# A change to a kernel

A Trainium2 kernel in raw Bass. Each change is traced through the code before it is run; then its result is given, and at the end why.

## The inputs

From the reference program:

~~~python
kernel_name = 'mk_xattn_ffn_d2_seqx_r4_b39f3d'
~~~

The reference program's inputs, by name, type and shape:

~~~text
x: float32 [4, 512, 512]
ctx_2048: float32 [4, 512, 512]
L0_ffn_Wr: float32 [512, 8]
L0_ffn_br: float32 [8]
L0_ffn_W1: float32 [512, 2048]
L0_ffn_b1: float32 [2048]
L0_ffn_W2: float32 [2048, 512]
L0_ffn_b2: float32 [512]
L0_ffn_A1: float32 [8, 16, 512]
L0_ffn_B1: float32 [8, 2048, 16]
L0_ffn_A2: float32 [8, 16, 2048]
L0_ffn_B2: float32 [8, 512, 16]
L1_xattn_Wq: float32 [512, 512]
L1_xattn_bq: float32 [512]
L1_xattn_Wkv: float32 [512, 1024]
L1_xattn_bkv: float32 [1024]
L1_xattn_Wp: float32 [512, 512]
L1_xattn_bp: float32 [512]
L1_ffn_w1: float32 [2048, 512]
L1_ffn_g1: float32 [512]
L1_ffn_w2: float32 [512, 2048]
L1_ffn_g2: float32 [2048]
~~~

## The kernel

This version passes the check below. Parts that the changes do not touch are left out, as marked.

~~~python
from contextlib import ExitStack
# ... lines 2 to 7 stand in the diff
ALU = mybir.AluOpType
ACT = mybir.ActivationFunctionType
AX = mybir.AxisListType.X
RMAX = bass.bass_isa.ReduceOp.max
RADD = bass.bass_isa.ReduceOp.add
P = 128
T = 2048
D = 512
F = 2048
NB = 4
KB = D // P
FB = F // P
TT = T // P
JT = D // P
E = 8
# ... lines 23 to 27 left out
LORA_SCALE = 2.0
# ... lines 29 to 37 left out
class Steps:
    def __init__(self, eng, sem, start=0, apart=None):
        self.eng, self.sem, self.start, self.n, self.apart = eng, sem, start, 0, apart
    def did(self, ins):
        ins.then_inc(self.sem, 1)
        self.n += 1
    def settle(self):
        self.eng.wait_ge(self.sem, self.start + self.n)
    def settle_apart(self):
        self.settle()
        self.eng.sem_inc(self.apart, 1)
    def then(self, ins):
        self.did(ins)
        self.settle()
def bcast(ap, n):
    return ap.unsqueeze(2).to_broadcast([ap.shape[0], ap.shape[1], n])
def blocks(ap, b):
    return ap.rearrange("p (a b) -> p a b", b=b)
def row(ap1, n):
# ... lines 57 to 69 stand in the diff
        def _(pool):
            pool.memset(c["ones"][:, :], 1.0).then_inc(sems["const"], 1)
            pool.memset(c["power"][:, :], -0.5).then_inc(sems["const"], 1)
            pool.wait_ge(sems["const"], 2)
            pool.affine_select(out=c["ident"][:, :], in_=c["ones"][:, :], compare_op=ALU.is_equal, fill=0.0,
                               base=0, pattern=[[-1, P]], channel_multiplier=1).then_inc(sems["const"], 1)
            pool.iota(c["expert"][:, :].rearrange("p (e r) -> p e r", e=E), [[1, E], [0, R]], base=0,
                      channel_multiplier=0, allow_small_or_imprecise_dtypes=True).then_inc(sems["const"], 1)
        @block.vector
        def _(dve):
            dve.wait_ge(sems["const"], 3)
            dve.tensor_copy(c["identb"][:, :], c["ident"][:, :])
def build_cross_quant(nc, c, a, x_in, ctxT, x1_d):
    with ExitStack() as ctx:
        m = Memory(nc, ctx)
        X = m.sb("a_x", [P, JT, D])
        CT = m.sb("a_ctxT", [P, KB, D])
        WV = m.sb("a_wsplit", [P, KB * D])
        Z = m.sb("a_z", [P, JT * D])
# ... lines 89 to 93 left out
        stats = m.sb("a_stats", [P, JT, 6])
        mv = m.sb("a_mv", [P, JT, 2])
        ve = m.sb("a_ve", [P, JT])
        rstd = m.sb("a_rstd", [P, JT])
# ... lines 98 to 105 left out
        ACC = m.ps("a_acc", [P, JT, D])
        x_in_s, ctx_in_s, out_s = m.sem("a_x_in"), m.sem("a_ctx_in"), m.sem("a_x1_out")
        ve_s, rstd_s, aw_s, awr_s = m.sem("a_ve_ready"), m.sem("a_rstd_ready"), m.sem("a_aw_ready"), m.sem("a_awr_ready")
        xq_s, wq_s, tp_s, xqt_s = m.sem("a_xq_ready"), m.sem("a_wq_ready"), m.sem("a_transposed"), m.sem("a_xqT_ready")
        acc_s, x1_s, v_s = m.sem("a_acc_ready"), m.sem("a_x1_ready"), m.sem("a_vector_steps")
        DVE_STEPS = 27
# ... lines 112 to 114 left out
        with nc.Block() as block:
            @block.sync
            def _(sp):
                with sp.Fori(0, NB) as n:
                    sp.wait_ge(x1_s, n + 1)
                    sp.wait_ge(out_s, n * 16 + 16)
                    sp.dma_start(X[:, :, :], x_in[bass.ds(n * D, D), :].rearrange("(j p) k -> p j k", p=P)).then_inc(x_in_s, 16)
                    sp.dma_start(CT[:, :, :], ctxT[:, bass.ds(n * D, D)].rearrange("(k p) n -> p k n", p=P)).then_inc(ctx_in_s, 16)
            @block.scalar
            def _(act):
                act.sem_inc(x1_s, 1)
                act.sem_inc(out_s, 16)
                with act.Fori(0, NB) as n:
                    act.dma_start(WM[:, 0, :], a["w1T"][bass.ds(n * P, P), :]).then_inc(wabs_in, 16)
                    act.dma_start(WM[:, 1, :].rearrange("p (f n) -> p f n", f=4), a["w2T"][bass.ds(n * 4 * P, 4 * P), :].rearrange("(f p) n -> p f n", p=P)).then_inc(wabs_in, 16)
# ... lines 130 to 140 left out
            def _(pool):
                with pool.Fori(0, NB) as n:
                    pool.wait_ge(aw_s, n + 1)
                    pool.sem_inc(c["apart_pool"], 1)
                    pool.partition_all_reduce(awr[:, :], aw[:, :], P, RMAX).then_inc(awr_s, 1)
                    pool.wait_ge(ve_s, n + 1)
                    pool.tensor_tensor(rstd[:, :], ve[:, :], c["power"][:, 0:JT], ALU.pow).then_inc(rstd_s, 1)
            @block.vector
            def _(dve):
                with dve.Fori(0, NB) as n:
                    st = Steps(dve, v_s, n * DVE_STEPS, c["apart_dve"])
                    dve.wait_ge(ctx_in_s, n * 16 + 16)
                    dve.tensor_reduce(aw[:, :], CTb, AX, ALU.max, apply_absolute_value=True).then_inc(aw_s, 1)
                    dve.wait_ge(x_in_s, n * 16 + 16)
# ... lines 155 to 160 left out
                    dve.tensor_scalar(ve[:, :], mv[:, :, 1], LN_EPS, None, ALU.add).then_inc(ve_s, 1)
# ... lines 162 to 171 left out
                    dve.wait_ge(rstd_s, n + 1)
# ... lines 173 to 186 left out
                    dve.wait_ge(acc_s, n + 1)
                    dve.tensor_tensor(X[:, :, :], X[:, :, :], ACC[:, :, :], ALU.add).then_inc(x1_s, 1)
                    assert st.n == DVE_STEPS, st.n
            @block.tensor
            def _(pe):
                with pe.Fori(0, NB) as n:
                    pe.wait_ge(xq_s, n + 1)
                    for k in range(KB):
                        for j in range(JT):
                            last = pe.transpose(TP[:, k, j * P:(j + 1) * P], Z[:, j * D + k * P:j * D + (k + 1) * P],
                                                c["ident"][:, :])
                        last.then_inc(tp_s, 1)
                    pe.wait_ge(wq_s, n + 1)
                    pe.wait_ge(xqt_s, n * KB + KB)
                    for j in range(JT):
                        for k in range(KB):
# ... lines 203 to 228 stand in the diff
        top = m.sb("b_top", [P, JT, 8])
        topi = m.sb("b_topi", [P, JT, 8], U32)
        topf = m.sb("b_topf", [P, JT, 8])
        s4 = m.sb("b_small", [P, 4, JT])
# ... lines 233 to 317 stand in the diff
                    dve.wait_ge(ex_s, n + 1)
                    st.then(dve.tensor_reduce(rsum, ex[:, :, :], AX, ALU.add))
                    st.then(dve.reciprocal(rsum, rsum))
                    st.did(dve.tensor_tensor(pr[:, :, :], ex[:, :, :], bcast(rsum, E), ALU.mult))
                    st.settle_apart()
                    for j in range(JT):
                        st.did(dve.max(top[:, j, :], pr[:, j, :]))
                    st.settle_apart()
                    for j in range(JT):
                        st.did(dve.max_index(topi[:, j, :], top[:, j, :], pr[:, j, :]))
                    st.settle()
                    st.did(dve.tensor_copy(topf[:, :, :], topi[:, :, :]))
                    st.did(dve.tensor_tensor(wsum, top[:, :, 0], top[:, :, 1], ALU.add))
                    st.then(dve.reciprocal(ratio, top[:, :, 0]))
                    st.then(dve.tensor_tensor(ratio, ratio, top[:, :, 1], ALU.mult))
                    for j in range(JT):
                        for k in range(2):
                            dve.tensor_scalar(MK[:, k, j, :], c["expert"][:, :], topf[:, j, k:k + 1], None,
                                              ALU.is_equal).then_inc(mk_s, 1)
# ... lines 337 to 368 stand in the diff
                        st.did(dve.scalar_tensor_tensor(X[:, j, :], ACC[:, j, :], top[:, j, 0:1], X[:, j, :],
# ... lines 370 to 426 stand in the diff
        WQ = m.sb("c_wq", [P, KB, D])
        WK = m.sb("c_wk", [P, KB, D])
        WVV = m.sb("c_wv", [P, KB, D])
        BQ = m.sb("c_bq", [P, D])
        BK = m.sb("c_bk", [P, D])
        BV = m.sb("c_bv", [P, KB])
        CTV = m.sb("c_ctx", [P, NB, KB, D])
# ... lines 434 to 438 left out
        X = m.sb("c_x", [P, 2, D])
        Z = m.sb("c_z", [P, D])
        ZT = m.sb("c_zT", [P, KB, P])
        CT = m.sb("c_ctx_tile", [P, 2, KB, P])
        stats = m.sb("c_stats", [P, 6])
        mv = m.sb("c_mv", [P, 2])
        ve = m.sb("c_ve", [P, 1])
        rstd = m.sb("c_rstd", [P, 1])
# ... lines 447 to 457 left out
        wv_in, w_in = m.sem("c_wv_in"), m.sem("c_w_in")
        cv_in = [m.sem("c_ctx_in_%d" % n) for n in range(NB)]
        x_in, ct_in, vo_s = ([m.sem("c_" + k + p) for p in ("_even", "_odd")] for k in ("x_in", "ctx_tile_in", "v_out"))
        pv_s, vt_s, vtb_s, vtr_s, vi_s = (m.sem("c_v_" + k) for k in ("product", "added", "steps", "transposed", "copied"))
        ve_s, rstd_s, z_s, zp_s, zt_s, pq_s = (m.sem("c_" + k) for k in ("ve_ready", "rstd_ready", "z_ready", "z_transposed", "zT_ready", "qk_product"))
        qf_s, qi_s, qtr_s, qit_s, sk_s, skp_s, out_s = (m.sem("c_" + k) for k in ("qk_added", "qk_steps", "qk_transposed", "qkT_ready", "sk_ready", "sk_transposed", "out"))
        v_s, v2_s = m.sem("c_vector_steps"), m.sem("c_vector_steps_v")
# ... lines 465 to 474 left out
        with nc.Block() as block:
            @block.sync
            def _(sp):
                def load_x(t, par):
                    sp.dma_start(X[:, par, :], x2_d[bass.ds(t * P, P), :]).then_inc(x_in[par], 16)
                def load_ctx(t, par):
                    sp.dma_start(CT[:, par, :, :], a["ctxT"][:, bass.ds(t * P, P)].rearrange("(k p) n -> p k n", p=P)).then_inc(ct_in[par], 16)
# ... lines 482 to 495 left out
                        sp.sem_inc(c["apart_sp"], 1)
                        load_x(i * 2 + par, par)
                        sp.wait_ge(pq_s, i * 2 + (par - 1))
                        sp.sem_inc(c["apart_sp"], 1)
# ... lines 500 to 504 left out
                    pool.tensor_tensor(rstd[:, :], ve[:, :], c["power"][:, 0:1], ALU.pow).then_inc(rstd_s, 1)
# ... lines 506 to 509 left out
                def body(i, par, half, norm, product, quant):
                    t = i + 2
                    if norm:
                        act.wait_ge(zp_s, t + 1)
                        if type(i) is not int or i > -2:
                            act.wait_ge(pq_s, t)
                        act.copy(ZT[:, :, :], blocks(PZ[:, :], P)).then_inc(zt_s, 1)
                    if quant:
                        if par == 0:
                            act.wait_ge(out_s, half * 48 + 48)
                        here = slice(par * P, (par + 1) * P)
                        for n, k in enumerate((1, 0)):
                            act.wait_ge(qtr_s, i * 2 + (n + 3))
                            act.copy(QIT[:, k, :, here], blocks(PTR[:, k, 0:256].bitcast(BF16), P)).then_inc(qit_s, 1)
                        act.wait_ge(skp_s, i + 2)
                        act.copy(SKT[:, here], PSK[:, :]).then_inc(qit_s, 1)
                        if par == 1:
                            act.wait_ge(qit_s, i * 3 + 6)
                            for to, of in ((s["qT"], QIT[:, 0, :, :]), (s["kT"], QIT[:, 1, :, :])):
                                act.dma_start(to[:, :, bass.ds(half * 2 * P, 2 * P)].rearrange("g p t -> p g t"), of).then_inc(out_s, 16)
                            act.dma_start(s["skT"][:, bass.ds(half * 2 * P, 2 * P)], SKT[:, :]).then_inc(out_s, 16)
# ... lines 531 to 555 left out
                    st = Steps(dve, v_s, at, c["apart_dve"])
# ... lines 557 to 559 left out
                        dve.sem_inc(c["apart_dve"], 1)
# ... lines 561 to 660 left out
def build_attention(nc, c, a, s):
# ... lines 662 to 667 left out
    with ExitStack() as ctx:
# ... lines 669 to 699 left out
        sc_s, mx_s, nb_s, exp_s = m.sem("d_scores_ready"), m.sem("d_scaled"), m.sem("d_bias_ready"), m.sem("d_exp_done")
        tr_s, eva_s, evd_s, av_s, o_s, v_s = (m.sem("d_" + k) for k in ("transposed", "copied_by_scalar", "copied_by_vector", "av_done", "o_ready", "vector_steps"))
        with nc.Block() as block:
            def steps(eng, body):
                for g in range(G):
                    for par in range(2):
                        body(g * TT + par, g * TT // 2, par, par, g)
                    with eng.Fori(1, TT // 2 - 1) as i:
                        for par in range(2):
                            body(i * 2 + (g * TT + par), i + g * TT // 2, i * 2 + par, par, g)
                    for par in range(2):
                        body(g * TT + TT - 2 + par, g * TT // 2 + TT // 2 - 1, TT - 2 + par, par, g)
# ... lines 712 to 717 left out
            def first(w):
# ... lines 719 to 729 left out
                    sp.sem_inc(c["apart_sp"], 1)
# ... lines 731 to 748 left out
                        sp.sem_inc(c["apart_sp"], 1)
# ... lines 750 to 809 left out
                def body(w, half, n, par, g):
                    for j in range(HG):
                        exp(w, n, par, g, j)
                        for u in ON_ACT:
                            if (u // 2 + 1) % HG == j and not (j == 0 and first(w)):
                                copy_out(w - 1 if j == 0 else w, u)
# ... lines 816 to 829 left out
                    dve.sem_inc(c["apart_dve"], 1)
# ... lines 831 to 869 left out
                def body(w, half, n, par, g):
                    st = Steps(dve, v_s, w * VS + FIRST)
                    n1, g1 = ahead(n, g, 1)
                    def between(u):
                        if u == 2 and not first(w):
                            output(w - 1, half - 1 + par, 1 - par, st)
                        if u == U:
                            inverse_sums(w, par, st)
                        for v in ON_DVE:
                            if u == v + 2 or (u == U and v + 2 > U):
                                copy_out(w, v)
                    if g1 is not None:
                        scale_tile(w + 1, n1, g1, st, between)
                        st.settle()
                        assert st.n == VS, st.n
                    else:
                        for u in range(U + 1):
                            between(u)
                        output(w, half, par, st)
# ... lines 889 to 935 left out
                def body(w, half, n, par, g):
                    for j in range(HG):
                        transposes(w, 2 * j)
                        transposes(w, 2 * j + 1)
                        k = 1 + (j + 1) // HG
                        _, gk = ahead(n, g, k)
                        for h in range(2):
                            if gk is not None:
                                scores(w + k, half + (par + k) // 2, (par + k) % 2, gk, (2 * j + 2) % U + h)
                            if j >= 1:
                                products(w, 2 * j - 2 + h, g, par)
                            elif not first(w):
                                products(w - 1, U - 2 + h, before(n, g)[1], 1 - par)
# ... lines 949 to 951 left out
def build_output_and_bitlinear(nc, c, a, s, x2_d, out):
    with ExitStack() as ctx:
# ... lines 954 to 959 left out
        X = m.sb("e_x", [P, TT, D])
# ... lines 961 to 963 left out
        stats = m.sb("e_stats", [P, 6])
        mv = m.sb("e_mv", [P, 2])
        ve = m.sb("e_ve", [P, 2])
# ... lines 967 to 983 left out
        PH = m.ps("e_ph", [P, F])
# ... lines 985 to 991 left out
        ve_s, rp_s, m1_s, al_s = (m.sem("e_" + k) for k in ("variance_ready", "power_ready", "largest_ready", "alpha_ready"))
        vh_s, rph_s, m2_s, al3_s = (m.sem("e_" + k) for k in ("hidden_square_ready", "hidden_power_ready", "hidden_largest_ready", "out_factor_ready"))
        xi_s, xp_s, xt_s, h_s, relu_s, sq_s, hg_s, rr_s = (m.sem("e_" + k) for k in (
            "x_steps_ready", "x_transposed", "xT_ready", "h_ready", "relu_ready", "h_squared", "hg_ready", "h_fourth_summed"))
        yi_s, yp_s, yt_s, py_s, y_s = (m.sem("e_" + k) for k in ("h_steps_ready", "h_transposed", "hT_ready", "py_ready", "y_ready"))
        v_s, p_s = m.sem("e_vector_steps"), m.sem("e_pool_steps")
# ... lines 998 to 1008 left out
        with nc.Block() as block:
            @block.sync
            def _(sp):
                sp.dma_start(BP[:, :], row(a["bp"], D)).then_inc(bp_in, 16)
                def load(t, par, half):
                    if type(t) is not int or t > 1:
                        sp.wait_ge(otp_s, t - 1)
                        sp.sem_inc(c["apart_sp"], 1)
                        sp.wait_ge(x_in[par], half * 16)
                        sp.sem_inc(c["apart_sp"], 1)
                    sp.dma_start(OA[:, par, :], s["o"][bass.ds(t * P, P), :]).then_inc(o_in[par], 16)
                    sp.dma_start(X[:, bass.ds(t, 1), :].rearrange("p o n -> p (o n)"), x2_d[bass.ds(t * P, P), :]).then_inc(x_in[par], 16)
                def store(t):
                    sp.wait_ge(y_s, t + 1)
                    sp.sem_inc(c["apart_sp"], 1)
# ... lines 1024 to 1051 left out
                        pool.tensor_tensor(rp[:, 1:2], ve[:, 1:2], c["power"][:, 0:1], ALU.pow).then_inc(rph_s, 1)
# ... lines 1053 to 1056 left out
                        pool.tensor_tensor(rp[:, 0:1], ve[:, 0:1], c["power"][:, 0:1], ALU.pow).then_inc(rp_s, 1)
# ... lines 1058 to 1108 left out
                    st = Steps(dve, v_s, at, c["apart_dve"])
# ... lines 1110 to 1115 left out
                            dve.sem_inc(c["apart_dve"], 1)
# ... lines 1117 to 1147 left out
                        dve.sem_inc(c["apart_dve"], 1)
# ... lines 1149 to 1173 left out
            def _(pe):
                def body(i, par, half, project, hidden, output):
# ... lines 1176 to 1191 left out
                    if hidden:
                        pe.wait_ge(xt_s, i + 1)
                        pe.wait_ge(relu_s, i * 2 + 2)
                        for q in range(F // 512):
# ... lines 1196 to 1198 left out
                            if q % 2 == 1:
                                last.then_inc(h_s, 1)
# ... lines 1201 to 1207 left out
                    if output:
                        if type(i) is not int or i > 1:
                            pe.wait_ge(y_s, i - 1)
                        for f in range(FB):
                            last = pe.matmul(PY[:, :], YIT[:, f, :], W2I[:, f, :], start=(f == 0), stop=(f == FB - 1))
# ... lines 1213 to 1221 left out
def build_program(nc, a, scratch, out, only=None):
    with ExitStack() as ctx:
        m = Memory(nc, ctx)
        c = {"ones": m.sb("ones", [P, P]), "ident": m.sb("ident", [P, P]), "identb": m.sb("identb", [P, P], BF16),
             "expert": m.sb("expert", [P, P]), "power": m.sb("power", [P, 16]),
# ... lines 1227 to 1233 stand in the diff
            build_cross_quant(nc, c, a, a["x"], a["ctxT"], scratch["x1"])
        if only is None or "B" in only:
            build_experts(nc, c, a, scratch["x1"], scratch["x2"])
        if only is None or "C" in only:
            build_projections(nc, c, a, scratch, scratch["x2"])
        c["wp"] = m.sb("wp_scaled", [P, KB, D])
        c["w1i"] = m.sb("w1_steps", [P, KB, F], BF16)
        c["w2i"] = m.sb("w2_steps", [P, FB, D], BF16)
        if only is None or "D" in only:
            build_attention(nc, c, a, scratch)
        if only is None or "E" in only:
# ... lines 1245 to 1277 left out
~~~

## The check

Each version is built for the chip and then run in the instruction-level simulator with its race detector on. The run must end, and the outputs must be finite and agree with the reference within bounds. A version can fail by a data race, a semaphore race, a deadlock, NaN or inf, wrong values, a read of memory that it has not written, or a refusal by the build. The simulator fills memory that was never written with NaN and refuses most reads of bytes that still belong to an earlier tile.

## Change 1, to the kernel above

~~~diff
--- before.py
+++ after.py
@@ -2,6 +2,7 @@
 import concourse.bass as bass
 from concourse import mybir
 F32 = mybir.dt.float32
+F32R = mybir.dt.float32r
 BF16 = mybir.dt.bfloat16
 U16 = mybir.dt.uint16
 U32 = mybir.dt.uint32
@@ -57,13 +58,16 @@
     return ap1.rearrange("(o n) -> o n", o=1).to_broadcast([P, n])
 class Memory:
     def __init__(self, nc, ctx):
-        self.nc, self.ctx = nc, ctx
+        self.nc, self.ctx, self.sems = nc, ctx, []
     def sb(self, name, shape, dt=F32):
         return self.ctx.enter_context(self.nc.sbuf_tensor(name, shape, dt))
     def ps(self, name, shape, dt=F32):
         return self.ctx.enter_context(self.nc.psum_tensor(name, shape, dt))
     def sem(self, name):
-        return self.ctx.enter_context(self.nc.semaphore(name))
+        self.sems.append(self.nc.alloc_semaphore(name))
+        return self.sems[-1]
+    def free_sems(self):
+        self.nc.clear_and_free_semaphores(self.sems)
 def build_constants(nc, sems, c):
     with nc.Block() as block:
         @block.gpsimd
@@ -203,26 +207,33 @@
                             last = pe.matmul(ACC[:, j, :], XQT[:, k, j * P:(j + 1) * P], CT[:, k, :],
                                              start=(k == 0), stop=(k == KB - 1))
                     last.then_inc(acc_s, 1)
+        m.free_sems()
 def build_experts(nc, c, a, x1_d, x2_d):
     with ExitStack() as ctx:
         m = Memory(nc, ctx)
         W1 = m.sb("b_w1", [P, KB, F])
         W2 = m.sb("b_w2", [P, FB, D])
-        A1T = m.sb("b_a1T", [P, KB, P])
         B1 = m.sb("b_b1cat", [P, F])
         A2T = m.sb("b_a2T", [P, FB, P])
-        B2 = m.sb("b_b2cat", [P, D])
-        WR = m.sb("b_wr", [P, KB, E])
+        W1S = m.sb("b_w1_split", [P, 2, 2, KB, P])
+        B1S = m.sb("b_b1_split", [P, 2, 2, P])
+        W2S = m.sb("b_w2_split", [P, 2, 2, D])
+        A2S = m.sb("b_a2_split", [P, 2, 2, P])
+        A1S = m.sb("b_a1_split", [P, 2, KB, P])
+        B2S = m.sb("b_b2_split", [P, 2, D])
+        WRS = m.sb("b_wr_split", [P, 2, KB * E])
         BR = m.sb("b_br", [P, E])
         BIAS1 = m.sb("b_bias1", [P, FB])
         BIAS2 = m.sb("b_bias2", [P, D])
         X = m.sb("b_x", [P, JT, D])
         Z = m.sb("b_z", [P, JT, D])
-        ZT = m.sb("b_zT", [P, KB, D])
+        ZTS = m.sb("b_zT_split", [P, 2, KB, D])
         stats = m.sb("b_stats", [P, JT, 6])
         mv = m.sb("b_mv", [P, JT, 2])
         ve = m.sb("b_ve", [P, JT])
         rstd = m.sb("b_rstd", [P, JT])
+        t2p_s = m.sem("b_t2_product")
+        lgt_s, lgc_s = m.sem("b_logitsT"), m.sem("b_logitsT_copied")
         lg = m.sb("b_logits", [P, JT, E])
         ex = m.sb("b_exp", [P, JT, E])
         pr = m.sb("b_probs", [P, JT, E])
@@ -233,85 +244,161 @@
         mxl, rsum, ratio, wsum = s4[:, 0, :], s4[:, 1, :], s4[:, 2, :], s4[:, 3, :]
         MK = m.sb("b_mask", [P, 2, JT, P], BF16)
         MT = m.sb("b_maskT", [P, 2, D], BF16)
-        DG = m.sb("b_diag", [P, JT, P])
         RB = m.sb("b_ratio_bcast", [P, D])
-        T1 = m.sb("b_t1", [P, 2, D])
-        AG = m.sb("b_gelu", [P, 2, 2, D])
-        MIX = m.sb("b_mix", [P, 2, D])
-        T2 = m.sb("b_t2", [P, 2, D])
+        TS = m.sb("b_t_split", [P, 2, 2, D])
+        AGS = m.sb("b_gelu_split", [P, 2, 2, 2, D])
+        MIXS = m.sb("b_mix_split", [P, 2, 2, D])
+        WHOLE = m.sb("b_whole", [P, 2, D])
+        MIX = m.sb("b_mix", [P, D])
+        DG = blocks(MIX[:, :], P)
+        LGT = WHOLE[0:E, 0, :]
         ACC = m.ps("b_acc", [P, JT, D])
         PT2 = m.ps("b_pt2", [P, 2, D])
         PH = m.ps("b_ph", [P, 2, D])
-        w_in, x_in_s, out_s = m.sem("b_w_in"), m.sem("b_x_in"), m.sem("b_x2_out")
-        ve_s, rstd_s, z_s, zp_s, zt_s = (m.sem("b_" + k) for k in ("ve_ready", "rstd_ready", "z_ready", "z_transposed", "zT_ready"))
-        lg_s, sh_s, ex_s, mk_s, mkp_s, mt_s = (m.sem("b_" + k) for k in ("logits", "shifted", "exp_done", "mask_ready", "mask_transposed", "maskT_ready"))
-        rb_s, t1_s, t1m_s = m.sem("b_ratio_product"), m.sem("b_t1_product"), m.sem("b_t1_masked")
-        h_s, g_s, mix_s, down_s = m.sem("b_h_ready"), m.sem("b_gelu_ready"), m.sem("b_mix_ready"), m.sem("b_down_done")
-        t2m_s, acc_s, x2_s, v_s = m.sem("b_t2_masked"), m.sem("b_acc_ready"), m.sem("b_x2_ready"), m.sem("b_vector_steps")
-        DVE_STEPS = 57
-        WLOADS = 10
+        small_in, z_in, x_in_s, out_s = m.sem("b_small_in"), m.sem("b_z_in"), m.sem("b_x_in"), m.sem("b_x2_out")
+        w_in = [m.sem("b_w_in_%d" % q) for q in range(4)]
+        ve_s, rstd_s, z_s, zp_s, zh_s, zl_s = (m.sem("b_" + k) for k in ("ve_ready", "rstd_ready", "z_ready", "z_transposed", "zT_high", "zT_low"))
+        sh0_s, sl0_s = m.sem("b_small_high"), m.sem("b_small_low")
+        lg_s, sh_s, ex_s, mk_s, mkp_s = (m.sem("b_" + k) for k in ("logits", "shifted", "exp_done", "mask_ready", "mask_transposed"))
+        rb_s, t1_s, t1r_s, th_s, t1m_s = (m.sem("b_" + k) for k in ("ratio_product", "t1_product", "t1_masked", "t_high", "t1_split"))
+        w1h_s, b1h_s, w2h_s = (m.sem("b_" + k) for k in ("w1_high", "b1_high", "w2_high"))
+        w1s_s, b1s_s, w2s_s, w1_s = (m.sem("b_" + k) for k in ("w1_split_ready", "b1_split_ready", "w2_split_ready", "w1_used"))
+        h_s, g_s, gh_s, mx_s, mh_s, lo_s, down_s = (m.sem("b_" + k) for k in (
+            "h_ready", "gelu_ready", "gelu_high", "mix_ready", "mix_high", "low_ready", "down_done"))
+        t2r_s, t2m_s, acc_s, x2_s, v_s = (m.sem("b_" + k) for k in ("t2_masked", "t2_split", "acc_ready", "x2_ready", "vector_steps"))
+        LN_AT, POW_AT, Z_AT, BIAS_AT = 2, 4, 6, 10
+        SMALL = ((WRS[:, :, :], X[:, 2, 0:KB * E]), (B2S[:, :, :], X[:, 1, :]), (A1S[:, :, :, :].rearrange("p h k e -> p h (k e)"), X[:, 0, :]))
+        W1B = lambda f: W1[:, :, f * P:(f + 1) * P]
+        def minus(eng, out, x, y):
+            return eng.tensor_tensor(out.bitcast(F32R), x, y, ALU.subtract)
+        def steps(eng, body):
+            with eng.Fori(0, NB - 1) as n:
+                body(n, True)
+            body(NB - 1, False)
         with nc.Block() as block:
             @block.sync
             def _(sp):
-                def load(to, of):
-                    sp.dma_start(to, of).then_inc(w_in, 16)
-                sp.dma_start(X[:, :, :], x1_d[0:D, :].rearrange("(j p) k -> p j k", p=P)).then_inc(x_in_s, 16)
-                load(WR[:, :, :], a["Wr"].rearrange("(k p) e -> p k e", p=P))
-                load(BR[:, :], row(a["br"], E))
-                load(A1T[:, :, :], a["A1T"].rearrange("(k p) e -> p k e", p=P))
-                load(BIAS1[:, :], a["b1"])
-                load(W1[:, :, :], a["W1"].rearrange("(k p) f -> p k f", p=P))
-                load(B1[:, :], a["B1c"])
-                load(A2T[:, :, :], a["A2T"].rearrange("(f p) e -> p f e", p=P))
-                load(W2[:, :, :], a["W2"].rearrange("(f p) d -> p f d", p=P))
-                load(B2[:, :], a["B2c"])
-                load(BIAS2[:, :], row(a["b2"], D))
-                with sp.Fori(1, NB) as n:
-                    sp.wait_ge(out_s, n * 16)
-                    sp.dma_start(X[:, :, :], x1_d[bass.ds(n * D, D), :].rearrange("(j p) k -> p j k", p=P)).then_inc(x_in_s, 16)
+                rows = lambda n: x1_d[bass.ds(n * D, D), :].rearrange("(j p) k -> p j k", p=P)
+                sp.dma_start(Z[:, :, :], rows(0)).then_inc(z_in, 16)
+                for to, of in ((X[:, 2, 0:KB * E].rearrange("p (k e) -> p k e", e=E), a["Wr"].rearrange("(k p) e -> p k e", p=P)),
+                               (BR[:, :], row(a["br"], E)), (blocks(X[:, 0, :], P), a["A1T"].rearrange("(k p) e -> p k e", p=P)),
+                               (BIAS1[:, :], a["b1"]), (X[:, 1, :], a["B2c"]), (BIAS2[:, :], row(a["b2"], D))):
+                    sp.dma_start(to, of).then_inc(small_in, 16)
+                for q in range(4):
+                    cols, fs = slice(q * F // 4, (q + 1) * F // 4), slice(q * FB // 4, (q + 1) * FB // 4)
+                    for to, of in ((W1[:, :, cols], a["W1"][:, cols].rearrange("(k p) f -> p k f", p=P)), (B1[:, cols], a["B1c"][:, cols]),
+                                   (W2[:, fs, :], a["W2"][cols, :].rearrange("(f p) d -> p f d", p=P)),
+                                   (A2T[:, fs, :], a["A2T"][cols, :].rearrange("(f p) e -> p f e", p=P))):
+                        sp.dma_start(to, of).then_inc(w_in[q], 16)
+                sp.wait_ge(sl0_s, 3)
+                sp.dma_start(X[:, :, :], rows(0)).then_inc(x_in_s, 16)
+                def body(n, follows):
+                    if follows:
+                        sp.wait_ge(zp_s, n * KB + KB)
+                        sp.dma_start(Z[:, :, :], rows(n + 1)).then_inc(z_in, 16)
+                    sp.wait_ge(x2_s, n + 2)
+                    sp.sem_inc(c["apart_sp"], 1)
+                    sp.dma_start(x2_d[bass.ds(n * D, D), :].rearrange("(j p) k -> p j k", p=P), X[:, :, :]).then_inc(out_s, 16)
+                    sp.wait_ge(out_s, n * 16 + 16)
+                    if follows:
+                        sp.sem_inc(c["apart_sp"], 1)
+                        sp.dma_start(X[:, :, :], rows(n + 1)).then_inc(x_in_s, 16)
+                steps(sp, body)
             @block.gpsimd
             def _(pool):
-                with pool.Fori(0, NB) as n:
-                    pool.wait_ge(ve_s, n + 1)
-                    pool.tensor_tensor(rstd[:, :], ve[:, :], c["power"][:, 0:JT], ALU.pow).then_inc(rstd_s, 1)
+                def low(to, of):
+                    return minus(pool, to(1), of, to(0))
+                def low_w1(f, count):
+                    pool.wait_ge(w1h_s, count + 1)
+                    low(lambda h: W1S[:, f % 2, h, :, :], W1B(f % FB)).then_inc(w1s_s, 1)
+                def low_b1(f, count):
+                    pool.wait_ge(b1h_s, count + 1)
+                    low(lambda h: B1S[:, f % 2, h, :], B1[:, f % FB * P:(f % FB + 1) * P]).then_inc(b1s_s, 1)
+                power = lambda count: (pool.wait_ge(ve_s, count), pool.tensor_tensor(
+                    rstd[:, :], ve[:, :], c["power"][:, 0:JT], ALU.pow).then_inc(rstd_s, 1))
+                power(1)
+                for f in range(2):
+                    low_w1(f, f)
+                    low_b1(f, f)
+                def body(n, follows):
+                    for f in range(FB):
+                        u = n * FB + f
+                        if f + 2 < FB or follows:
+                            low_w1(f + 2, u + 2)
+                        pool.wait_ge(w2h_s, u * 2 + 2)
+                        low(lambda h: W2S[:, f % 2, h, :], W2[:, f, :]).then_inc(w2s_s, 1)
+                        low(lambda h: A2S[:, f % 2, h, :], A2T[:, f, :]).then_inc(w2s_s, 1)
+                        if f + 2 < FB or follows:
+                            low_b1(f + 2, u + 2)
+                        if f == POW_AT and follows:
+                            power(n + 2)
+                steps(pool, body)
             @block.scalar
             def _(act):
-                act.wait_ge(w_in, 16 * WLOADS)
-                with act.Fori(0, NB) as n:
+                act.sem_inc(down_s, 2)
+                act.sem_inc(x2_s, 1)
+                def high(to, of):
+                    return act.copy(to.bitcast(F32R), of)
+                def start(n):
                     for k in range(KB):
                         act.wait_ge(zp_s, n * KB + k + 1)
-                        act.copy(ZT[:, k, :], ACC[:, k, :]).then_inc(zt_s, 1)
+                        high(ZTS[:, 0, k, :], PH[:, k % 2, :]).then_inc(zh_s, 1)
+                start(0)
+                act.wait_ge(small_in, 16 * 6)
+                for t, whole in SMALL:
+                    high(t[:, 0, :], whole).then_inc(sh0_s, 1)
+                def body(n, follows):
+                    act.wait_ge(lgt_s, n + 1)
+                    act.copy(LGT, PT2[0:E, 0, :]).then_inc(lgc_s, 1)
                     act.wait_ge(sh_s, n + 1)
                     act.activation(ex[:, :, :], lg[:, :, :], ACT.Exp).then_inc(ex_s, 1)
+                    for k in range(2):
+                        act.wait_ge(t1r_s, n * 2 + k + 1)
+                        high(TS[:, 0, k, :], WHOLE[:, k, :]).then_inc(th_s, 1)
                     for f in range(FB):
+                        u = n * FB + f
                         for k in range(2):
-                            act.wait_ge(h_s, n * (2 * FB) + 2 * f + k + 1)
-                            if k == 0 and f >= 2:
-                                act.wait_ge(down_s, n * FB + f - 1)
-                            act.activation(AG[:, f % 2, k, :], PH[:, f % 2, :], ACT.Gelu_apprx_tanh,
+                            act.wait_ge(h_s, u * 2 + k + 1)
+                            if f >= 1:
+                                act.wait_ge(lo_s, u * 3 + (k - 2))
+                            act.activation(WHOLE[:, k, :], PH[:, f % 2, :], ACT.Gelu_apprx_tanh,
                                            bias=BIAS1[:, f:f + 1]).then_inc(g_s, 1)
-                    act.wait_ge(x2_s, n + 1)
-                    act.dma_start(x2_d[bass.ds(n * D, D), :].rearrange("(j p) k -> p j k", p=P), X[:, :, :]).then_inc(out_s, 16)
-                act.wait_ge(out_s, 16 * NB)
+                            act.wait_ge(g_s, u * 2 + k + 1)
+                            act.wait_ge(down_s, u + 1)
+                            high(AGS[:, f % 2, 0, k, :], WHOLE[:, k, :]).then_inc(gh_s, 1)
+                        act.wait_ge(mx_s, u + 1)
+                        high(MIXS[:, f % 2, 0, :], MIX[:, :]).then_inc(mh_s, 1)
+                    act.wait_ge(t2r_s, n + 1)
+                    high(TS[:, 0, 0, :], WHOLE[:, 0, :]).then_inc(th_s, 1)
+                    if follows:
+                        start(n + 1)
+                steps(act, body)
             @block.vector
             def _(dve):
-                dve.wait_ge(w_in, 16 * WLOADS)
-                with dve.Fori(0, NB) as n:
-                    st = Steps(dve, v_s, n * DVE_STEPS, c["apart_dve"])
-                    dve.wait_ge(x_in_s, n * 16 + 16)
+                def low(t, whole):
+                    return minus(dve, t[:, 1], whole, t[:, 0])
+                def mean_and_variance(n, st):
+                    dve.wait_ge(z_in, n * 16 + 16)
+                    dve.sem_inc(c["apart_dve"], 1)
                     for j in range(JT):
-                        st.did(dve.bn_stats(stats[:, j, :], X[:, j, :]))
+                        st.did(dve.bn_stats(stats[:, j, :], Z[:, j, :]))
                     st.settle_apart()
                     for j in range(JT):
                         st.did(dve.bn_aggr(mv[:, j, :], stats[:, j, :]))
                     st.settle()
                     dve.tensor_scalar(ve[:, :], mv[:, :, 1], LN_EPS, None, ALU.add).then_inc(ve_s, 1)
+                def normalise(n):
                     dve.wait_ge(rstd_s, n + 1)
                     for j in range(JT):
-                        dve.tensor_scalar(Z[:, j, :], X[:, j, :], mv[:, j, 0:1], rstd[:, j:j + 1],
+                        dve.tensor_scalar(Z[:, j, :], Z[:, j, :], mv[:, j, 0:1], rstd[:, j:j + 1],
                                           ALU.subtract, ALU.mult).then_inc(z_s, 1)
+                def start(n):
+                    for k in range(KB):
+                        dve.wait_ge(zh_s, n * KB + k + 1)
+                        minus(dve, ZTS[:, 1, k, :], PH[:, k % 2, :], ZTS[:, 0, k, :]).then_inc(zl_s, 1)
+                def router(n, st):
                     dve.wait_ge(lg_s, n + 1)
-                    st.then(dve.tensor_tensor(lg[:, :, :], blocks(PH[:, 0, 0:JT * E], E),
+                    st.then(dve.tensor_tensor(lg[:, :, :], blocks(PT2[:, 0, 0:JT * E], E),
                                               BR[:, :].unsqueeze(1).to_broadcast([P, JT, E]), ALU.add))
                     st.then(dve.tensor_reduce(mxl, lg[:, :, :], AX, ALU.max))
                     dve.tensor_tensor(lg[:, :, :], lg[:, :, :], bcast(mxl, E), ALU.subtract).then_inc(sh_s, 1)
@@ -337,32 +424,80 @@
                         dve.tensor_scalar(DG[:, j, :], c["ident"][:, :], ratio[:, j:j + 1], None,
                                           ALU.mult).then_inc(mk_s, 1)
                     dve.wait_ge(mkp_s, n + 1)
-                    st.did(dve.tensor_copy(MT[:, :, :], PT2[:, :, 0:D // 2].bitcast(BF16)))
+                    st.did(dve.tensor_copy(MT[:, :, :], ACC[:, 1:3, 0:D // 2].bitcast(BF16)))
                     dve.wait_ge(rb_s, n + 1)
                     st.did(dve.tensor_copy(RB[:, :], ACC[:, 0, :]))
                     dve.wait_ge(t1_s, n + 1)
                     st.settle()
+                    dve.scalar_tensor_tensor(WHOLE[:, 0, :], PT2[:, 1, :], LORA_SCALE, MT[:, 0, :], ALU.mult, ALU.mult).then_inc(t1r_s, 1)
+                    st.did(dve.scalar_tensor_tensor(WHOLE[:, 1, :], PT2[:, 1, :], LORA_SCALE, MT[:, 1, :], ALU.mult, ALU.mult))
+                    st.settle()
+                    dve.wait_ge(t1r_s, n * 2 + 1)
+                    dve.tensor_tensor(WHOLE[:, 1, :], WHOLE[:, 1, :], WHOLE[:, 0, :], ALU.subtract).then_inc(t1r_s, 1)
+                    dve.wait_ge(t1r_s, n * 2 + 2)
                     for k in range(2):
-                        st.did(dve.scalar_tensor_tensor(T1[:, k, :], PH[:, 1, :], LORA_SCALE, MT[:, k, :],
-                                                        ALU.mult, ALU.mult))
+                        dve.wait_ge(th_s, n * 3 + k + 1)
+                        low(TS[:, :, k, :], WHOLE[:, k, :]).then_inc(t1m_s, 1)
+                def high_w1(f):
+                    dve.tensor_copy(W1S[:, f % 2, 0, :, :].bitcast(F32R), W1B(f % FB)).then_inc(w1h_s, 1)
+                def high_b1(f):
+                    dve.tensor_copy(B1S[:, f % 2, 0, :].bitcast(F32R), B1[:, f % FB * P:(f % FB + 1) * P]).then_inc(b1h_s, 1)
+                first = Steps(dve, v_s, 0, c["apart_dve"])
+                mean_and_variance(0, first)
+                normalise(0)
+                start(0)
+                for n, (t, whole) in enumerate(SMALL):
+                    dve.wait_ge(sh0_s, n + 1)
+                    low(t, whole).then_inc(sl0_s, 1)
+                dve.wait_ge(w_in[0], 64)
+                for f in range(2):
+                    high_w1(f)
+                    high_b1(f)
+                PER_STEP = 55
+                def body(n, follows):
+                    st = Steps(dve, v_s, n * PER_STEP + first.n, c["apart_dve"])
+                    router(n, st)
+                    for f in range(FB):
+                        u = n * FB + f
+                        mix, gelu = MIXS[:, f % 2, :, :], AGS[:, f % 2, :, :, :]
+                        dve.wait_ge(w_in[(f + 2) % FB * 4 // FB], 64)
+                        if f + 2 < FB or follows:
+                            dve.wait_ge(w1_s, u + 1)
+                            high_w1(f + 2)
+                        dve.wait_ge(down_s, u + 1)
+                        dve.tensor_copy(W2S[:, f % 2, 0, :].bitcast(F32R), W2[:, f, :]).then_inc(w2h_s, 1)
+                        dve.tensor_copy(A2S[:, f % 2, 0, :].bitcast(F32R), A2T[:, f, :]).then_inc(w2h_s, 1)
+                        dve.wait_ge(g_s, u * 2 + 2)
+                        if f >= 1:
+                            dve.wait_ge(lo_s, u * 3)
+                        st.then(dve.tensor_tensor(MIX[:, :], WHOLE[:, 1, :], RB[:, :], ALU.mult))
+                        dve.tensor_tensor(MIX[:, :], MIX[:, :], WHOLE[:, 0, :], ALU.add).then_inc(mx_s, 1)
+                        if f + 2 < FB or follows:
+                            dve.wait_ge(h_s, u * 2 + 2)
+                            high_b1(f + 2)
+                        for k in range(2):
+                            dve.wait_ge(gh_s, u * 2 + k + 1)
+                            low(gelu[:, :, k, :], WHOLE[:, k, :]).then_inc(lo_s, 1)
+                        dve.wait_ge(mh_s, u + 1)
+                        low(mix, MIX[:, :]).then_inc(lo_s, 1)
+                        if follows and f == LN_AT:
+                            mean_and_variance(n + 1, st)
+                        if follows and f == Z_AT:
+                            normalise(n + 1)
+                        if f == BIAS_AT:
+                            dve.wait_ge(x_in_s, n * 16 + 16)
+                            for j in range(JT):
+                                st.did(dve.scalar_tensor_tensor(X[:, j, :], BIAS2[:, :], wsum[:, j:j + 1], X[:, j, :], ALU.mult, ALU.add))
+                    dve.wait_ge(t2p_s, n + 1)
+                    st.did(dve.scalar_tensor_tensor(WHOLE[:, 1, :], PT2[:, 1, :], LORA_SCALE, MT[:, 1, :], ALU.mult, ALU.mult))
+                    st.did(dve.scalar_tensor_tensor(WHOLE[:, 0, :], PT2[:, 0, :], LORA_SCALE, MT[:, 0, :], ALU.mult, ALU.mult))
                     st.settle()
-                    dve.tensor_tensor(T1[:, 1, :], T1[:, 1, :], T1[:, 0, :], ALU.subtract).then_inc(t1m_s, 1)
-                    for f in range(FB):
-                        dve.wait_ge(g_s, n * (2 * FB) + 2 * f + 2)
-                        if f >= 2:
-                            dve.wait_ge(down_s, n * FB + f - 1)
-                        st.then(dve.tensor_tensor(MIX[:, f % 2, :], AG[:, f % 2, 1, :], RB[:, :], ALU.mult))
-                        dve.tensor_tensor(MIX[:, f % 2, :], MIX[:, f % 2, :], AG[:, f % 2, 0, :], ALU.add).then_inc(mix_s, 1)
-                    dve.wait_ge(down_s, n * FB + FB)
-                    st.did(dve.tensor_tensor(T2[:, 0, :], PT2[:, 0, :], MT[:, 0, :], ALU.mult))
-                    st.did(dve.tensor_tensor(T2[:, 1, :], PT2[:, 1, :], MT[:, 1, :], ALU.mult))
-                    st.settle()
-                    st.then(dve.tensor_tensor(T2[:, 1, :], T2[:, 1, :], RB[:, :], ALU.mult))
-                    st.then(dve.tensor_tensor(T2[:, 0, :], T2[:, 0, :], T2[:, 1, :], ALU.add))
-                    dve.tensor_scalar(T2[:, 0, :], T2[:, 0, :], LORA_SCALE, None, ALU.mult).then_inc(t2m_s, 1)
-                    for j in range(JT):
-                        st.did(dve.scalar_tensor_tensor(X[:, j, :], BIAS2[:, :], wsum[:, j:j + 1], X[:, j, :],
-                                                        ALU.mult, ALU.add))
+                    st.then(dve.tensor_tensor(WHOLE[:, 1, :], WHOLE[:, 1, :], RB[:, :], ALU.mult))
+                    dve.tensor_tensor(WHOLE[:, 0, :], WHOLE[:, 0, :], WHOLE[:, 1, :], ALU.add).then_inc(t2r_s, 1)
+                    dve.wait_ge(th_s, n * 3 + 3)
+                    low(TS[:, :, 0, :], WHOLE[:, 0, :]).then_inc(t2m_s, 1)
+                    if follows:
+                        start(n + 1)
                     st.settle()
                     dve.wait_ge(acc_s, n + 1)
                     for j in range(JT):
@@ -370,57 +505,94 @@
                                                         ALU.mult, ALU.add))
                     st.settle()
                     dve.sem_inc(x2_s, 1)
-                    assert st.n == DVE_STEPS, st.n
+                    assert not follows or st.n == PER_STEP, st.n
+                steps(dve, body)
             @block.tensor
             def _(pe):
-                pe.wait_ge(w_in, 16 * WLOADS)
-                with pe.Fori(0, NB) as n:
+                def product(out, left, right, start, stop, again=False):
+                    r = lambda t: t.bitcast(F32R)
+                    pe.matmul(out, r(left[0]), r(right[0]), start=start, stop=False, skip_group_check=again)
+                    pe.matmul(out, r(left[1]), r(right[0]), start=False, stop=False, skip_group_check=again)
+                    return pe.matmul(out, r(left[0]), r(right[1]), start=False, stop=stop, skip_group_check=again)
+                both = lambda of: (of(0), of(1))
+                zT = lambda k: both(lambda h: ZTS[:, h, k, :])
+                def start(n):
                     pe.wait_ge(z_s, n * JT + JT)
                     for k in range(KB):
+                        if k >= 2:
+                            pe.wait_ge(zl_s, n * KB + k - 1)
                         for j in range(JT):
-                            last = pe.transpose(ACC[:, k, j * P:(j + 1) * P], Z[:, j, k * P:(k + 1) * P], c["ident"][:, :])
+                            last = pe.transpose(PH[:, k % 2, j * P:(j + 1) * P], Z[:, j, k * P:(k + 1) * P], c["ident"][:, :])
                         last.then_inc(zp_s, 1)
-                    pe.wait_ge(zt_s, n * KB + KB)
+                def w1(n, f):
+                    u = n * FB + f
+                    pe.wait_ge(w1s_s, u + 1)
+                    if f >= 2:
+                        pe.wait_ge(g_s, u * 2 - 2)
+                    for k in range(KB):
+                        last = product(PH[:, f % 2, :], both(lambda h: W1S[:, f % 2, h, k, :]), zT(k), k == 0, False)
+                    last.then_inc(w1_s, 1)
+                def adapter(n, f, k):
+                    product(PH[:, f % 2, :], both(lambda h: B1S[:, f % 2, h, :]), both(lambda h: TS[:, h, k, :]),
+                            False, True, k == 1).then_inc(h_s, 1)
+                def down(n, f):
+                    u = n * FB + f
+                    pe.wait_ge(w2s_s, u * 2 + 2)
+                    pe.wait_ge(lo_s, u * 3 + 2)
+                    for k in range(2):
+                        last = product(PT2[:, k, :], both(lambda h: A2S[:, f % 2, h, :]), both(lambda h: AGS[:, f % 2, h, k, :]), f == 0, f == FB - 1)
+                    if f == FB - 1:
+                        last.then_inc(t2p_s, 1)
+                    pe.wait_ge(lo_s, u * 3 + 3)
                     for j in range(JT):
-                        for k in range(KB):
-                            last = pe.matmul(PH[:, 0, j * E:(j + 1) * E], ZT[:, k, j * P:(j + 1) * P], WR[:, k, :],
-                                             start=(k == 0), stop=(k == KB - 1))
+                        last = product(ACC[:, j, :], both(lambda h: MIXS[:, f % 2, h, j * P:(j + 1) * P]), both(lambda h: W2S[:, f % 2, h, :]), f == 0, False)
+                    last.then_inc(down_s, 1)
+                start(0)
+                pe.wait_ge(sl0_s, 3)
+                def body(n, follows):
+                    pe.wait_ge(zl_s, n * KB + KB)
+                    for k in range(KB):
+                        last = product(PT2[0:E, 0, :], both(lambda h: WRS[:, h, k * E:(k + 1) * E]), zT(k), k == 0, k == KB - 1)
+                    last.then_inc(lgt_s, 1)
+                    for k in range(KB):
+                        last = product(PT2[:, 1, :], both(lambda h: A1S[:, h, k, :]), zT(k), k == 0, k == KB - 1)
+                    last.then_inc(t1_s, 1)
+                    pe.wait_ge(lgc_s, n + 1)
+                    pe.sem_inc(c["apart_pe"], 1)
+                    for j in range(JT):
+                        last = pe.transpose(PT2[:, 0, j * E:(j + 1) * E], LGT[:, j * P:(j + 1) * P], c["ident"][0:E, 0:E])
                     last.then_inc(lg_s, 1)
-                    for k in range(KB):
-                        last = pe.matmul(PH[:, 1, :], A1T[:, k, :], ZT[:, k, :], start=(k == 0), stop=(k == KB - 1))
-                    last.then_inc(t1_s, 1)
+                    w1(n, 0)
+                    w1(n, 1)
                     pe.wait_ge(mk_s, n * 3 * JT + 3 * JT)
+                    pe.wait_ge(x2_s, n + 1)
                     for k in range(2):
                         for j in range(JT):
-                            last = pe.transpose(PT2[:, k, j * P // 2:(j + 1) * P // 2].bitcast(BF16), MK[:, k, j, :], c["identb"][:, :])
+                            last = pe.transpose(ACC[:, 1 + k, j * P // 2:(j + 1) * P // 2].bitcast(BF16), MK[:, k, j, :], c["identb"][:, :])
                     last.then_inc(mkp_s, 1)
                     for j in range(JT):
                         last = pe.matmul(ACC[:, 0, j * P:(j + 1) * P], c["ones"][:, :], DG[:, j, :], start=True, stop=True)
                     last.then_inc(rb_s, 1)
-                    def down(f):
-                        pe.wait_ge(mix_s, n * FB + f + 1)
-                        for j in range(JT):
-                            pe.matmul(ACC[:, j, :], MIX[:, f % 2, j * P:(j + 1) * P], W2[:, f, :], start=(f == 0), stop=False)
-                        for k in range(2):
-                            last = pe.matmul(PT2[:, k, :], A2T[:, f, :], AG[:, f % 2, k, :], start=(f == 0), stop=(f == FB - 1))
-                        last.then_inc(down_s, 1)
-                    pe.wait_ge(t1m_s, n + 1)
                     for f in range(FB):
-                        if f >= 2:
-                            pe.wait_ge(g_s, n * (2 * FB) + 2 * (f - 2) + 2)
-                        for k in range(KB):
-                            pe.matmul(PH[:, f % 2, :], W1[:, k, f * P:(f + 1) * P], ZT[:, k, :], start=(k == 0), stop=False)
-                        pe.matmul(PH[:, f % 2, :], B1[:, f * P:(f + 1) * P], T1[:, 0, :], start=False, stop=True).then_inc(h_s, 1)
+                        u = n * FB + f
+                        if f == 0:
+                            pe.wait_ge(t1m_s, n * 2 + 2)
+                        pe.wait_ge(b1s_s, u + 1)
+                        adapter(n, f, 0)
+                        if 1 <= f < FB - 1:
+                            w1(n, f + 1)
+                        pe.wait_ge(g_s, u * 2 + 1)
+                        adapter(n, f, 1)
                         if f >= 1:
-                            down(f - 1)
-                        pe.wait_ge(g_s, n * (2 * FB) + 2 * f + 1)
-                        pe.matmul(PH[:, f % 2, :], B1[:, f * P:(f + 1) * P], T1[:, 1, :], start=False, stop=True,
-                                  skip_group_check=True).then_inc(h_s, 1)
-                    down(FB - 1)
+                            down(n, f - 1)
+                    down(n, FB - 1)
+                    if follows:
+                        start(n + 1)
                     pe.wait_ge(t2m_s, n + 1)
                     for j in range(JT):
-                        last = pe.matmul(ACC[:, j, :], T2[:, 0, j * P:(j + 1) * P], B2[:, :], start=False, stop=True)
+                        last = product(ACC[:, j, :], both(lambda h: TS[:, h, 0, j * P:(j + 1) * P]), both(lambda h: B2S[:, h, :]), False, True)
                     last.then_inc(acc_s, 1)
+                steps(pe, body)
 def build_projections(nc, c, a, s, x2_d):
     with ExitStack() as ctx:
         m = Memory(nc, ctx)
@@ -1227,7 +1399,7 @@
              "wabs": m.sb("weight_sums", [P, 2, NB]), "mw": m.sb("weight_means", [P, 5]),
              "sq": m.sb("query_scales", [P, TT, H]), "sv": m.sb("value_scales", [P, KB]),
              "apart_dve": m.sem("apart_dve"), "apart_pool": m.sem("apart_pool"),
-             "apart_sp": m.sem("apart_sp")}
+             "apart_sp": m.sem("apart_sp"), "apart_pe": m.sem("apart_pe")}
         sems = {"const": m.sem("const")}
         build_constants(nc, sems, c)
         if only is None or "A" in only:
~~~

### Trace

1. Hunks in order.
- `F32R` added.
- `Memory.sem` allocates and records semaphores; `free_sems` is added and called only at the end of `build_cross_quant`.
- `build_experts` buffers: split pairs W1S, B1S, W2S, A2S, A1S, B2S, WRS, ZTS, TS, AGS, MIXS. WHOLE and MIX are single, `DG` views MIX, and `LGT` views WHOLE.
- Its semaphores are replaced, and the loop becomes a Fori over 0..2 plus a peeled body(3).
- SP, Pool, ACT, DVE and PE bodies are rewritten. Masks move to ACC banks 1 and 2, z transposes to PH, logits to PT2 bank 0.
- `apart_pe` added.

2. Space. W1 and W2 take 65536 bytes, B1 and A2T 16384, W1S and W2S 16384, B1S and A2S 4096, A1S and B2S 8192, X and Z 16384, ZTS 16384, AGS 16384, TS and MIXS 16384, WHOLE and MIX 6144, BIAS2, MK, MT and RB 8192, and the small tiles about 1.5 KB. That is about 192,000 bytes plus a few KB of constants, against about 212,992 usable. PSUM is 4+2+2 = 8 banks. Both fit.

3. Semaphores. Does leaving B to E unfreed exhaust the semaphores? B holds 48. The printed lists give C about 32, A about 16, and D and E roughly 30 to 35 each; part is left out, but with A's freed before B allocates, the sum held stays near 150. A's clear stands after its Block. How that helper orders the clear before B's `act.sem_inc(down_s, 2)` is not printed, so no fault can be drawn from it.

4. Vector step count, `PER_STEP = 55`. Router: 5 up to `pr`, 4 max, 4 max_index, then 4 to `ratio` = 17; MT, RB and WHOLE[1] make 20. Sixteen MIX products make 36, `mean_and_variance` 8 makes 44, bias 4 makes 48, two T2 products and one multiply make 51, the final four make 55. `first.n` is 8. The counts agree, and the last body is exempt from the assert.

5. Start. Pool `power(1)` waits ve_s 1; DVE normalises; PE transposes k=0,1 into PH 0,1, and k=2 waits zl_s 1. ACT copies high (zh_s), DVE subtracts (zl_s). PH 0 is reused only after zl_s 1, which follows zh_s 1. ACT waits small_in 96 (six loads) before splitting X[0..2]; SP reloads X only after sl0_s 3. BR and BIAS1 are covered by the same 96.

6. W1S ring. DVE `high_w1(f + 2)` waits `w1_s >= u+1`, so the old slot has been consumed. Pool's low half waits w1h_s u+3, and PE's `w1` waits w1s_s. At f=14 the index 16%16 loads f=0 of the next batch, and w1(n+1,0) waits w1s_s (n+1)*16+1, which matches. In the last body both sides skip f=14,15. Pool reads W1 without a w_in wait, but w1h_s follows DVE's `w_in` wait of 64; f=2 reaches index 4 and quarter 1, as needed.

7. B1S. `high_b1(f+2)` waits h_s 2u+2, both adapters finished. W2S and A2S: down_s is seeded with 2, so `>= u+1` at u=2 means 3, down(0) complete, the same slot. At u=0 and 1 the seed suffices. PE's increments of down_s depend on ACT work after the seed, so the two sources cannot be confused; x2_s likewise.

8. WHOLE has one copy. Could gelu(u) overwrite data still being read? ACT waits lo_s 3u-2 for k=0 and 3u-1 for k=1: DVE's low of u-1 for that k. MIX's multiply is settled; its add is covered by mx_s u, waited on by ACT earlier. At f=0 no lo_s wait exists, but h_s requires adapter 0, which waits t1m_s 2n+2, after both TS splits. `LGT` in WHOLE[0]: DVE's T1 write follows lg_s, so the PE transpose has read it. For n+1, PE issues logits only after t2m_s n+1, so the old WHOLE[0] is free.

9. MIX and DG. MIX(u) waits `lo_s >= 3u` and follows mh_s u. DG's PE read ends at rb_s, which DVE waits for before f=0. MIXS and AGS slots are guarded by down_s in ACT; the DVE lows follow gh_s and mh_s.

10. PH banks. `w1(f+1)` waits g_s 2u, both gelus of u-1 done. `adapter(f,1)` waits g_s 2u+1, so ACT has left that bank. At the batch head w1(n,0) and w1(n,1) follow zl_s full. start(n+1) follows down(15), which waits lo_s 3u+2 and so both gelus. The second adapter accumulates with start=False, and bits set by `k == 0` persist in the bank, since the other group is in the other bank.

11. PT2 and ACC. Logits in rows 0..7 of PT2 bank 0 are copied (lgc_s) before `transpose` writes that bank; meanwhile PE works in bank 1. down(0) with start=True follows lo_s, after DVE's reads of logits and T1. Mask transposes into ACC 1,2 wait x2_s n+1, after the previous final reads. MT and RB are copied before lo_s can release down(0). The bf16 width is 4*64 words = 512 halves, matching `0:D // 2`.

12. A cycle at the batch end? PE start(n+1) k=2 waits zl_s, which DVE reaches after t2m_s; that needs only ACT's th_s 3n+3 from t2r_s, ahead of ACT's start. PE needs z_s, done at f=6. Z's reload waits zp_s n*4+4. Pool's power at f=4 needs ve_s from DVE's f=2. No cycle appears. ZTS rewrites follow the new zp_s, after all old matmuls, which TensorE completes in program order, as the Trainium skill's TensorE page states.

13. X. Bias waits x_in_s 16n+16, settles before the ACC add, and x2_s n+2 releases the store; SP waits out_s before reloading, and again at the end.

14. Values. TS[0] is S·T1·M0 and TS[1] S·T1·M1 minus it, as before. T2 folds S into both products. Each product is hi·hi + lo·hi + hi·lo, dropping only lo·lo. Every F32R operand is written through an F32R output, ZTS low included. Pool's operands are all SBUF. Each DVE subtract or multiply has at most one PSUM input.

15. Weighing: no fault is met on the printed lines. The riskiest access is gelu's write to the single WHOLE, closed by `act.wait_ge(lo_s, u * 3 + (k - 2))`. Remaining doubt lies in the F32R rules and the semaphore clear. The forecast is a pass.

Verdict before the run: it passes the check (chance of passing: 77 in 100).

### Result

The version failed with a semaphore race.

~~~text
SemaphoreRace: PE (I-2603) waits for semaphore $118 b_z_ready >= 4 but is not ordered after Pool (I-362) (cleared it to 0), which can make it false again: on hardware the wait may pass before that, after it, or never.
~~~

## Trying a fix

The message says that PE's wait for `b_z_ready` >= 4 is not ordered after Pool's instruction I-362, which cleared semaphore $118 to 0. The 4 is `n * JT + JT` at n = 0 in PE's `start(0)`. The only `clear_and_free_semaphores` call printed is `m.free_sems()` after phase A's Block, so $118 is likely an A number handed out again as `z_s`. Nothing in phase B's sections orders PE, or SP, ACT and DVE, after that clear before their first waits and increments. Their first waits and increments on reused numbers can meet the clear too. The added `m.free_sems()` set this off. One repair is a signal from Pool, after the clear, on a semaphore that was not cleared. `const` outlives A and stands at four increments; a fifth from Pool, awaited by the other four engines, keeps the freeing and covers every reused number.

~~~diff
--- before.py
+++ after.py
@@ -279,4 +279,5 @@
             @block.sync
             def _(sp):
+                sp.wait_ge(c["const"], 5)
                 rows = lambda n: x1_d[bass.ds(n * D, D), :].rearrange("(j p) k -> p j k", p=P)
                 sp.dma_start(Z[:, :, :], rows(0)).then_inc(z_in, 16)
@@ -317,4 +318,5 @@
                 power = lambda count: (pool.wait_ge(ve_s, count), pool.tensor_tensor(
                     rstd[:, :], ve[:, :], c["power"][:, 0:JT], ALU.pow).then_inc(rstd_s, 1))
+                pool.sem_inc(c["const"], 1)
                 power(1)
                 for f in range(2):
@@ -336,4 +338,5 @@
             @block.scalar
             def _(act):
+                act.wait_ge(c["const"], 5)
                 act.sem_inc(down_s, 2)
                 act.sem_inc(x2_s, 1)
@@ -444,4 +447,5 @@
                     dve.tensor_copy(B1S[:, f % 2, 0, :].bitcast(F32R), B1[:, f % FB * P:(f % FB + 1) * P]).then_inc(b1h_s, 1)
                 first = Steps(dve, v_s, 0, c["apart_dve"])
+                dve.wait_ge(c["const"], 5)
                 mean_and_variance(0, first)
                 normalise(0)
@@ -548,4 +552,5 @@
                         last = product(ACC[:, j, :], both(lambda h: MIXS[:, f % 2, h, j * P:(j + 1) * P]), both(lambda h: W2S[:, f % 2, h, :]), f == 0, False)
                     last.then_inc(down_s, 1)
+                pe.wait_ge(c["const"], 5)
                 start(0)
                 pe.wait_ge(sl0_s, 3)
@@ -1402,4 +1407,5 @@
              "apart_sp": m.sem("apart_sp"), "apart_pe": m.sem("apart_pe")}
         sems = {"const": m.sem("const")}
+        c.update(sems)
         build_constants(nc, sems, c)
         if only is None or "A" in only:
~~~

Pool adds its fifth count after its own clear, and SP, ACT, DVE and PE each wait for 5 before touching any semaphore of phase B, so every reused number is ordered after the clear. The four earlier counts are two memsets, `affine_select` and `iota`. No semaphore or memory is added, and Pool waits for nobody before signalling, so no cycle arises. The remaining risk is a second fault in the F32R operands or rings, hidden so far. A pass is likelier. Chance of passing: 77 in 100.

The patched version passed the check.

The run confirms that the handshake on `const` cures the fault: Pool's fifth count follows its clear, and four engines wait for it. The patched version was not run on a chip. No wait was tested alone. SP's first loads now wait for the clear. The signal stands only in `build_experts`, so a build whose `only` names A and C but not B would still lack it; `free_sems` is the place to mend that.

## Why change 1 failed

The deciding rule comes from the message: a wait and a clear that can make it false again must be ordered against each other, and a wait of the next phase belongs after the clear. The closing of cross-quant's Block does not supply that order, because the clear is emitted after it. Before the change each semaphore came from `self.ctx.enter_context(self.nc.semaphore(name))` and was given up when the `ExitStack` closed; that version passed.

A chip is exposed too. The Trainium skill's architecture page says that engines run in parallel and synchronise only through semaphores. PE could pass early on a stale count, or, if `down_s` also holds a number that A freed, the clear could erase ACT's seed. Neither was run.

The trace in hindsight. Step 3 reached the place and left it. It noted that "A's clear stands after its Block", then concluded that "no fault can be drawn from it" because the helper's body is not printed. The helper's name already gives the needed facts: a clear, and numbers free for reuse. The step asked only about ACT's seed and never about the first waits on reused numbers. The needed question was which line makes each engine follow the clear. No printed line did before the first waits and increments of B, and the message shows that entering B's Block did not do it for PE.

Step 7 is incomplete. It says that the two sources of `down_s` "cannot be confused", but counts only increments and does not ask whether `down_s` holds a number that A freed, which would make Pool's clear a third writer; the numbers are not printed. Step 15 lists "the semaphore clear" as remaining doubt yet forecasts a pass, and its "no fault is met on the printed lines" is false: they show the clear and no line that orders the other engines' first waits and increments after it. The counts of 48 semaphores in B and 55 vector steps hold.

To carry over. When a change clears and frees semaphores between phases, find the line that orders each engine's first wait or increment on a reused number after that clear. A Block that closed before the clear does not supply this order.
